# A change to a kernel

A Trainium2 kernel in raw Bass. Each change is traced through the code before it is run; then its result is given, and at the end why.

## The inputs

The reference program's inputs, by name, type and shape:

~~~text
x: float32 [8, 256, 256]
ctx_1024: float32 [8, 256, 256]
mask_Bx1x1xS2_if1: int32 [8, 1, 1, 256]
g_xattn: float32 [2]
g_ffn: float32 [2]
L0_xattn_Wq: float32 [256, 256]
L0_xattn_Wk: float32 [256, 256]
L0_xattn_Wv: float32 [256, 256]
L0_xattn_Wo: float32 [256, 256]
L0_ffn_Wg: float32 [256, 8]
L0_ffn_bg: float32 [8]
L0_ffn_W1: float32 [8, 256, 1024]
L0_ffn_b1: float32 [8, 1024]
L0_ffn_W2: float32 [8, 1024, 256]
L0_ffn_b2: float32 [8, 256]
L1_xattn_Wq: float32 [256, 256]
L1_xattn_Wkv: float32 [256, 512]
L1_xattn_Wp: float32 [256, 256]
L1_xattn_bp: float32 [256]
L1_xattn_ln_g: float32 [16]
L1_xattn_ln_b: float32 [16]
L1_ffn_wqkv: float32 [2, 256, 1536]
L1_ffn_q_scale: float32 [2, 64]
L1_ffn_k_scale: float32 [2, 64]
L1_ffn_wo: float32 [2, 512, 256]
L1_ffn_ln_g: float32 [2, 256]
L1_ffn_ln_b: float32 [2, 256]
L1_ffn_w1: float32 [2, 256, 1364]
L1_ffn_b1: float32 [2, 1364]
L1_ffn_w2: float32 [2, 682, 256]
L1_ffn_b2: float32 [2, 256]
~~~

## The kernel

This version passes the check below. Parts that the changes do not touch are left out, as marked.

~~~python
from contextlib import ExitStack
import concourse.bass as bass
from concourse import mybir
ALU = mybir.AluOpType
LOG_EXP = "natural_log_exp_and_others"
ACT = mybir.ActivationFunctionType
AX = mybir.AxisListType
F32 = mybir.dt.float32
BF16 = mybir.dt.bfloat16
I32 = mybir.dt.int32
P = 128
B, S, D = 8, 256, 256
T = B * S
C = D // P
W = 2 * S
PAIRS = T // W
TT = W // P
NT = T // P
E, FF = 8, 1024
FC = FF // P
# ... lines 21 to 23 left out
H2, D2 = 8, 64
INNER = H2 * D2
DEPTH = 2
HID = int(D * 4 * 2 / 3)
HC = -(-HID // P)
# ... lines 29 to 35 stand in the diff
        self.sem = stack.enter_context(nc.semaphore(name))
        self.per = per
    def at(self, step, k):
        return step * self.per + (self.per + k)
    def before(self, step, k):
        return step * self.per + k
def start_ahead(engine, signals):
    for s in signals:
        engine.sem_inc(s.sem, s.per)
def spread(ap, n, at):
    shape = list(ap.shape)
    shape.insert(at, n)
    return ap.unsqueeze(at).to_broadcast(shape)
def attend_linear(nc, io, sh):
    with ExitStack() as st:
        def sb(name, shape, dt=F32):
            return st.enter_context(nc.sbuf_tensor("a_" + name, shape, dt))
        def pb(name):
            return st.enter_context(nc.psum_tensor("a_" + name, [P, 512], F32))
        def sig(name, per):
            return Signal(st, nc, "a_" + name, per)
# ... lines 57 to 62 left out
        squares = sb("squares", [P, C, W])
# ... lines 64 to 69 left out
        zeros = sb("zeros", [P, D])
# ... lines 71 to 73 left out
        ps_o, ps_logit = pb("ps_o"), pb("ps_logit")
        loaded = st.enter_context(nc.semaphore("a_loaded"))
        zeroed = st.enter_context(nc.semaphore("a_zeroed"))
        waited = st.enter_context(nc.semaphore("a_waited"))
        eps_set = st.enter_context(nc.semaphore("a_eps_set"))
        slots_zeroed = st.enter_context(nc.semaphore("a_slots_zeroed"))
        gates = st.enter_context(nc.semaphore("a_gates"))
# ... lines 81 to 86 left out
        centred_done = sig("centred_done", 2)
        squared = sig("squared", 2)
        logged = sig("logged", 2)
        rstd_done = sig("rstd_done", 2)
# ... lines 91 to 94 left out
        added = sig("added", C)
        logit_ready = sig("logit_ready", 1)
        logit_done = sig("logit_done", 1)
        weights = [(wkv, io["L0_Wkv"]), (wq, io["L0_Wq"]), (wo, io["L0_Wo"]), (wg, io["Wg"])]
# ... lines 99 to 102 left out
        with nc.Block() as block:
# ... lines 104 to 124 left out
            def _(pe):
                start_ahead(pe, [norm_ready, kv_ready, ktv_ready, q_ready, o_ready, logit_ready])
                pe.wait_ge(loaded, nloads)
                mean256 = sh["mat"]("mean256")
# ... lines 129 to 252 left out
                                            spread(sh["mat"]("heads16"), 2 * C, 1), ALU.mult).then_inc(ktv_masked.sem, 1)
# ... lines 254 to 263 left out
def route(nc, io, sh):
    with ExitStack() as st:
        def sb(name, shape, dt=F32):
            return st.enter_context(nc.sbuf_tensor("r_" + name, shape, dt))
# ... lines 268 to 275 left out
        first = sb("first", [P, E + 1])
        base = sb("base", [P, E])
# ... lines 278 to 329 left out
                nc.tensor.matmul(ps_before[:, 0:NT * E], sh["mat"]("before"), rhs, start=True, stop=True)
                nc.tensor.matmul(ps_total[:, 0:NT * E], sh["mat"]("ones"), rhs, start=True, stop=True).then_inc(counted, 1)
# ... lines 332 to 339 left out
def experts(nc, io, sh):
    with ExitStack() as st:
        def sb(name, shape, dt=F32):
            return st.enter_context(nc.sbuf_tensor("m_" + name, shape, dt))
        def pb(name):
            return st.enter_context(nc.psum_tensor("m_" + name, [P, 512], F32))
        def sem(name):
            return st.enter_context(nc.semaphore("m_" + name))
        U = UNROLL
# ... lines 349 to 357 left out
        ps_t = pb("ps_t")
# ... lines 359 to 362 left out
        turned = Signal(st, nc, "m_turned", U)
        turned_copied = Signal(st, nc, "m_turned_copied", U)
        hid_ready = Signal(st, nc, "m_hid_ready", U * FC)
        gelu_done = Signal(st, nc, "m_gelu_done", U * FC)
# ... lines 367 to 398 left out
                            mm = nc.tensor.transpose(ps_t[:, c * P:(c + 1) * P], xr[u][:, c * P:(c + 1) * P], sh["mat"]("ident"))
# ... lines 400 to 439 left out
def attend_heads(nc, io, sh):
    with ExitStack() as st:
        def sb(name, shape, dt=F32):
            return st.enter_context(nc.sbuf_tensor("h_" + name, shape, dt))
        def pb(name):
            return st.enter_context(nc.psum_tensor("h_" + name, [P, 512], F32))
        def sig(name, per):
            return Signal(st, nc, "h_" + name, per)
        G = 2 * D1
        HC1 = P // D1
        UNITS = 2 * C
        STEPS = UNITS * HC1
        BATCH = HC1 // 2
        RING = 2 * BATCH
        LAG_T, LAG_V = 2, 3
# ... lines 455 to 458 left out
        ones = sb("ones", [P, 2, G])
# ... lines 460 to 463 left out
        centred, squares = sb("centred", [P, C, W]), sb("squares", [P, C, W])
        log, rstd, normed = sb("log", [P, W]), sb("rstd", [P, W]), sb("normed", [P, C, W])
        hlog = [sb(f"hlog{i}", [P, W]) for i in range(2)]
        sq = [sb(f"sq{i}", [P, W]) for i in range(2)]
# ... lines 468 to 472 left out
        peak = sb("peak", [P, 3, 2])
        prob = [sb(f"prob{i}", [P, 2, S]) for i in range(3)]
        probT = [sb(f"probT{i}", [P, 2, S]) for i in range(RING)]
        rsum = sb("rsum", [P, 2, S])
        oT = sb("oT", [P, C, W])
        ps_s = [pb(f"ps_s{i}") for i in range(3)]
        ps_t = [pb(f"ps_t{i}") for i in range(2)]
        ps_o, ps_sum = pb("ps_o"), pb("ps_sum")
# ... lines 481 to 486 left out
        waited = st.enter_context(nc.semaphore("h_waited"))
# ... lines 488 to 491 left out
        centred_done = sig("centred_done", 1)
        squared = sig("squared", 1)
        logged = sig("logged", 1)
        rstd_done = sig("rstd_done", 1)
        normed_done = sig("normed_done", 1)
        v_ready = sig("v_ready", 2)
        v_copied = sig("v_copied", 2)
        proj_ready = sig("proj_ready", 4)
# ... lines 500 to 505 left out
        s_ready = sig("s_ready", STEPS)
        peaked = sig("peaked", STEPS)
        exp_done = sig("exp_done", 2 * STEPS)
        t_ready = sig("t_ready", STEPS)
        t_copied = sig("t_copied", STEPS)
        pv_ready = sig("pv_ready", STEPS // BATCH)
        summed = sig("summed", UNITS)
        o_done = sig("o_done", UNITS)
        out_ready = sig("out_ready", C)
        added = sig("added", C)
# ... lines 516 to 522 left out
        with nc.Block() as block:
# ... lines 524 to 544 left out
            def _(pe):
# ... lines 546 to 549 left out
                mean256, mean16, ident = sh["mat"]("mean256"), sh["mat"]("mean16"), sh["mat"]("ident")
                with pe.Fori(0, PAIRS) as i:
# ... lines 552 to 570 left out
                    def project(g):
# ... lines 572 to 575 left out
                        for c in range(C):
                            w, of = (wkv, ctx) if g < 2 else (wq, normed)
# ... lines 578 to 599 left out
                    def tick(s):
# ... lines 601 to 623 left out
                        if s >= LAG_V and (s - LAG_V) % BATCH == BATCH - 1:
                            n = s - LAG_V - (BATCH - 1)
                            c, b = unit(n)
                            odd, half = n % HC1 // BATCH, n // HC1 % 2
# ... lines 628 to 704 left out
            def _(dve):
# ... lines 706 to 726 left out
                    then(nc.vector.tensor_scalar(k_scale[:, h, :], cols[:, 2:4], sh["mat"]("mean16")[:, h * D1:h * D1 + 1],
                                                 float(D1), ALU.mult, ALU.mult))
                then(nc.vector.tensor_scalar(bias[:], cols[:, 0:2], tanh[:, 2:3], None, ALU.mult))
                nc.vector.tensor_scalar(wp[:], wp[:], tanh[:, 2:3], None, ALU.mult).then_inc(prepared, 1)
                with dve.Fori(0, PAIRS) as i:
# ... lines 732 to 746 left out
                    def tick(s):
# ... lines 748 to 756 left out
                        if s > LAG_V and (s - LAG_V) % HC1 == HC1 - 1:
                            u = (s - LAG_V) // HC1
                            c, b = unit(u * HC1)
                            half = slice(u % 2 * S, (u % 2 + 1) * S)
# ... lines 761 to 772 left out
def load_attention_weights(engine, io, weights, one):
    engine.dma_start(weights["wqkv"][:], io["F_wqkv"][one].rearrange("l (c p) n -> p (l c) n", p=P)).then_inc(weights["attention_in"], 16)
    engine.dma_start(weights["scales"][:], io["F_scales"][one].rearrange("l p n -> p (l n)")).then_inc(weights["attention_in"], 16)
def load_output_weights(engine, io, weights, one):
    engine.dma_start(weights["wo"][:], io["F_wo"][one].rearrange("l (c p) n -> p (l c) n", p=P)).then_inc(weights["output_in"], 16)
def load_feed_weights(engine, io, weights, one):
    full = HID - HL
    for to, of in [(weights["cols"][:], io["F_cols"][one].rearrange("l p n -> p (l n)")),
                   (weights["w1"][:], io["F_w1"][one].rearrange("l (c p) n -> p (l c) n", p=P)),
                   (weights["w2"][:, 0:HC - 1, :], io["F_w2"][one, 0:full, :].rearrange("l (c p) n -> p (l c) n", p=P)),
                   (weights["w2"][0:HL, HC - 1, :], io["F_w2"][one, full:HID, :].rearrange("l p n -> p (l n)"))]:
        engine.dma_start(to, of).then_inc(weights["feed_in"], 16)
def start_layers(nc, io, sh):
    with ExitStack() as st:
        def sig(name):
            return Signal(st, nc, "y_" + name, 2)
        centred, squares = ([st.enter_context(nc.sbuf_tensor(f"y_{n}{i}", [P, C, W], F32)) for i in range(2)]
# ... lines 790 to 794 left out
        centred_done, y_done = sig("centred_done"), sig("y_done")
        squared, logged, rstd_done = sig("squared"), sig("logged"), sig("rstd_done")
# ... lines 797 to 799 left out
        with nc.Block() as block:
# ... lines 801 to 805 left out
            def _(pe):
                start_ahead(pe, [mean_ready, var_ready])
                mean256 = sh["mat"]("mean256")
# ... lines 809 to 820 left out
            def _(dve):
                start_ahead(dve, [centred_done, y_done])
                with dve.Fori(0, PAIRS // 2) as i:
# ... lines 824 to 828 left out
                    for n in range(2):
                        dve.wait_ge(rstd_done.sem, rstd_done.at(i, n + 1))
                        nc.vector.tensor_tensor(y_all[:, :, tokens(i, n)], centred[n][:], spread(rstd[n][:], C, 1),
                                                ALU.mult).then_inc(y_done.sem, 1)
            @block.scalar
            def _(act):
                start_ahead(act, [squared, logged, rstd_done])
                with act.Fori(0, PAIRS // 2) as i:
                    for n in range(2):
                        act.wait_ge(centred_done.sem, centred_done.at(i, n + 1))
                        nc.scalar.activation(squares[n][:], centred[n][:], ACT.Square).then_inc(squared.sem, 1)
                    for n in range(2):
                        act.wait_ge(var_ready.sem, var_ready.at(i, n + 1))
                        nc.scalar.activation(log[n][:], ps_var[n][:], ACT.Ln, bias=sh["eps"][:]).then_inc(logged.sem, 1)
                        act.wait_ge(logged.sem, logged.at(i, n + 1))
                        nc.scalar.activation(rstd[n][:], log[n][:], ACT.Exp, scale=-0.5).then_inc(rstd_done.sem, 1)
def local_layers(nc, io, sh):
    with ExitStack() as st:
        def sb(name, shape, dt=F32):
            return st.enter_context(nc.sbuf_tensor("l_" + name, shape, dt))
        def pb(name):
            return st.enter_context(nc.psum_tensor("l_" + name, [P, 512], F32))
        def sem(name):
            return st.enter_context(nc.semaphore("l_" + name))
        def sig(name, per):
            return Signal(st, nc, "l_" + name, per)
# ... lines 855 to 881 stand in the diff
        ps_s = [pb(f"ps_s{i}") for i in range(3)]
        ps_t = [pb(f"ps_t{i}") for i in range(2)]
        ps_o = [pb(f"ps_o{i}") for i in range(2)]
# ... lines 885 to 891 stand in the diff
        v_copied = sig("v_copied", TT)
        proj_ready = sig("proj_ready", 2 * QC)
# ... lines 894 to 900 stand in the diff
        cos_done = sig("cos_done", 2 * QC)
        sin_done = sig("sin_done", 2 * QC)
        rope_sum = sig("rope_sum", 2 * QC)
        rope_even = sig("rope_even", QC)
        rope_done = sig("rope_done", 2 * QC)
        s_ready = sig("s_ready", STEPS)
        peaked = sig("peaked", STEPS)
        exp_done = sig("exp_done", 2 * STEPS)
        t_ready = sig("t_ready", STEPS)
# ... lines 910 to 915 stand in the diff
        added = sig("added", C)
        norm_ready = sig("norm_ready", 2)
        centred_done = sig("centred_done", 1)
        squared = sig("squared", 1)
        logged = sig("logged", 1)
        rstd_done = sig("rstd_done", 1)
# ... lines 922 to 925 left out
        gelu_done = sig("gelu_done", HC)
        hid_done = sig("hid_done", HC)
        ff_ready = sig("ff_ready", C)
        grown = sig("grown", C)
# ... lines 930 to 932 left out
        def now_y(i, c):
            return y_all[:, c, bass.ds(i * W, W)]
        def two(ap):
            return ap.rearrange("p (b t) -> p b t", b=2)
        def t_copied(n, step):
            s = t_odd if n % 2 else t_even
            return s.sem, s.at(step, n // 2 + 1)
        with nc.Block() as block:
# ... lines 941 to 961 stand in the diff
                        for t in range(TT):
                            pe.wait_ge(v_copied.sem, v_copied.at(i, t - 1))
                            for c in range(C):
# ... lines 965 to 977 stand in the diff
                        else:
                            pe.wait_ge(floored.sem, floored.at(i, g - 1))
                        nc.tensor.matmul(ps_o[g % 2][:], heads64, sq[g % 2][:], start=True, stop=True).then_inc(length_ready.sem, 1)
                    def front_qk(i, o_free, norm_variance=None):
                        for g in range(2 * QC):
                            pe.wait_ge(sq_done.sem, sq_done.at(i, g - 1))
                            for c in range(C):
                                mm = nc.tensor.matmul(ps_t[g % 2][:], wqkv[:, c, g * P:(g + 1) * P], hT[:, c, :],
# ... lines 986 to 995 stand in the diff
                        def tick(s):
                            if s < STEPS:
                                b, h = s // H2, s % H2
# ... lines 999 to 1008 stand in the diff
                                mm.then_inc(s_ready.sem, 1)
                            if LAG_T <= s < STEPS + LAG_T:
                                n = s - LAG_T
                                if n < 2:
                                    pe.wait_ge(sq_done.sem, sq_done.at(i, 2 * QC))
# ... lines 1014 to 1016 left out
                                for k in range(3):
                                    mm = nc.tensor.transpose(ps_t[n % 2][:, k * P:(k + 1) * P], prob[n % 3][:, k * P:(k + 1) * P], ident)
                                mm.then_inc(t_ready.sem, 1)
                            if s > LAG_V and (s - LAG_V) % 2:
                                n = s - LAG_V - 1
                                b, h, bank = n // H2, n % H2, ps_o[n // 2 % 2]
                                pe.wait_ge(o_done.sem, o_done.at(i, n // 2 - 1))
                                pe.wait_ge(*t_copied(n, i))
                                pe.wait_ge(*t_copied(n + 1, i))
                                for of_ones in range(2):
                                    for k in range(2):
                                        for j in range(2):
                                            w = ones[:] if of_ones else V[:, 2 * b + k, (h + j) * D2:(h + j + 1) * D2]
                                            mm = nc.tensor.matmul(bank[j * D2:(j + 1) * D2, of_ones * S + k * P:(of_ones + 1) * S], w,
# ... lines 1031 to 1037 stand in the diff
                        for m in range(C):
                            for c in range(QC):
                                mm = nc.tensor.matmul(ps_o[m][:], wo[:, c, m * P:(m + 1) * P], oT[:, c, :],
                                                      start=(c == 0), stop=(c == QC - 1))
                            mm.then_inc(out_ready.sem, 1)
# ... lines 1043 to 1045 left out
                        for c in range(C):
                            mm = nc.tensor.matmul(ps_g[:], mean256, h_ff[:, c, :], start=(c == 0), stop=(c == C - 1))
                        mm.then_inc(norm_ready.sem, 1)
                        def norm_variance():
                            pe.wait_ge(squared.sem, squared.at(i, 1))
                            for c in range(C):
                                mm = nc.tensor.matmul(ps_g[:], mean256, squares[:, c, :], start=(c == 0), stop=(c == C - 1))
                            mm.then_inc(norm_ready.sem, 1)
                        if last:
                            norm_variance()
# ... lines 1056 to 1062 stand in the diff
                            m = hrows(j)
                            pe.wait_ge(gelu_done.sem, gelu_done.at(i, j - 1))
                            for c in range(C):
                                mm = nc.tensor.matmul(ps_t[j % 2][0:m, :], w1[:, c, HID + j * P:HID + j * P + m], h2[:, c, :],
                                                      start=(c == 0), stop=(c == C - 1))
                            mm.then_inc(g_ready.sem, 1)
                            pe.wait_ge(hid_done.sem, hid_done.at(i, j - 1))
                            for c in range(C):
                                mm = nc.tensor.matmul(ps_s[j % 2][0:m, :], w1[:, c, j * P:j * P + m], h2[:, c, :],
                                                      start=(c == 0), stop=(c == C - 1))
                            mm.then_inc(a_ready.sem, 1)
                        if not last:
                            pe.wait_ge(floored.sem, floored.at(i + 1, 2 * QC))
                        for m in range(C):
                            for j in range(HC):
                                n = hrows(j)
                                if m == 0:
                                    pe.wait_ge(hid_done.sem, hid_done.at(i, j + 1))
                                mm = nc.tensor.matmul(ps_o[m][:], w2[0:n, j, m * P:(m + 1) * P], hid[0:n, j, :],
                                                      start=(j == 0), stop=(j == HC - 1))
# ... lines 1083 to 1098 stand in the diff
                        act.sem_inc(waited, 1)
                        nc.scalar.copy(to[:, 0, :], now_y(pair, 0))
                        late = two(to[:, 1, :])[:, :, 1:S]
                        nc.scalar.copy(late, two(now_y(pair, 1))[:, :, 0:S - 1]).then_inc(signal.sem, 1)
                    def front_v(i):
                        for t in range(TT):
                            act.wait_ge(v_ready.sem, v_ready.at(i, t + 1))
                            nc.scalar.copy(V[:, t, :], ps_s[t % 2][:]).then_inc(v_copied.sem, 1)
                    def length(i, g):
                        act.wait_ge(floored.sem, floored.at(i, g + 1))
                        nc.scalar.activation(ln[g % 2][:], fl[g % 2][:], ACT.Ln).then_inc(ln_done.sem, 1)
                        act.wait_ge(ln_done.sem, ln_done.at(i, g + 1))
                        act.wait_ge(rope_done.sem, rope_done.at(i, g - 1))
                        nc.scalar.activation(rn[g % 2][:], ln[g % 2][:], ACT.Exp, scale=-0.5).then_inc(rn_done.sem, 1)
# ... lines 1113 to 1121 stand in the diff
                                length(i, g - 1)
                            if g in between:
                                between[g]()
                        length(i, 2 * QC - 1)
                    def body(pair, last):
                        i = l * PAIRS + pair
                        nc.scalar.preload_act_table_set(LOG_EXP)
                        if not last:
                            act.wait_ge(proj_ready.sem, proj_ready.at(i, 2 * QC))
                            shift(hT, pair + 1, shifted)
                        def tick(s):
                            if s < STEPS:
                                act.wait_ge(peaked.sem, peaked.at(i, s + 1))
# ... lines 1135 to 1148 stand in the diff
                        if not last:
                            front_v(i + 1)
                        def norm_squares():
                            act.wait_ge(centred_done.sem, centred_done.at(i, 1))
                            nc.scalar.activation(squares[:], centred[:], ACT.Square).then_inc(squared.sem, 1)
                        def norm_deviation():
                            act.wait_ge(norm_ready.sem, norm_ready.at(i, 2))
                            nc.scalar.activation(log[:], ps_g[:], ACT.Ln, bias=sh["eps"][:]).then_inc(logged.sem, 1)
                            act.wait_ge(logged.sem, logged.at(i, 1))
                            nc.scalar.activation(rstd[:], log[:], ACT.Exp, scale=-0.5).then_inc(rstd_done.sem, 1)
                        def norm_scale():
                            act.wait_ge(weights["feed_in"], l * (16 * FEED_LOADS) + 16 * FEED_LOADS)
                            act.wait_ge(normed_done.sem, normed_done.at(i, 1))
                            for c in range(C):
                                nc.scalar.activation(h2[:, c, :], normed[:, c, :], ACT.Identity, scale=cols[:, c:c + 1],
# ... lines 1164 to 1170 left out
                        for j in range(HC):
                            m = hrows(j)
                            act.wait_ge(g_ready.sem, g_ready.at(i, j + 1))
                            act.wait_ge(hid_done.sem, hid_done.at(i, j - 1))
                            nc.scalar.activation(gelu[j % 2][0:m, :], ps_t[j % 2][0:m, :], ACT.Gelu,
                                                 bias=cols[0:m, 6 + HC + j:7 + HC + j]).then_inc(gelu_done.sem, 1)
# ... lines 1177 to 1182 stand in the diff
                        body(pair, last=False)
                    body(PAIRS - 1, last=True)
            @block.gpsimd
            def _(pool):
                start_ahead(pool, [rope_sum, rope_even, rope_done])
                with pool.Fori(0, DEPTH * PAIRS) as i:
                    for g in range(2 * QC):
                        pool.wait_ge(sin_done.sem, sin_done.at(i, g + 1))
                        nc.gpsimd.tensor_tensor(tc[g % 2][:], ta[g % 2][:], tb[g % 2][:], ALU.add).then_inc(rope_sum.sem, 1)
                        pool.wait_ge(rope_sum.sem, rope_sum.at(i, g + 1))
                        pool.wait_ge(rn_done.sem, rn_done.at(i, g + 1))
                        if g < QC:
                            nc.gpsimd.tensor_tensor(qT[:, g, :], tc[g % 2][:], rn[g % 2][:], ALU.mult).then_inc(rope_done.sem, 1)
                        else:
                            for odd in range(2):
                                rows = slice(odd * D2, (odd + 1) * D2)
                                done = rope_done if odd else rope_even
                                nc.gpsimd.tensor_tensor(kT[odd][rows, g - QC, :], tc[g % 2][rows, :], rn[g % 2][rows, :],
                                                        ALU.mult).then_inc(done.sem, 1)
# ... lines 1202 to 1254 stand in the diff
                            nc.vector.tensor_tensor(now_y(pair, m), ps_o[m][:], now_y(pair, m), ALU.add).then_inc(added.sem, 1)
                        dve.wait_ge(norm_ready.sem, norm_ready.at(i, 1))
                        nc.vector.tensor_tensor(centred[:], h_ff[:], spread(ps_g[:], C, 1), ALU.subtract).then_inc(centred_done.sem, 1)
                        def normalise():
                            dve.wait_ge(rstd_done.sem, rstd_done.at(i, 1))
                            nc.vector.tensor_tensor(normed[:], centred[:], spread(rstd[:], C, 1), ALU.mult).then_inc(normed_done.sem, 1)
# ... lines 1261 to 1264 left out
                        dve.wait_ge(weights["feed_in"], l * (16 * FEED_LOADS) + 16 * FEED_LOADS)
                        for j in range(HC):
                            m = hrows(j)
                            dve.wait_ge(a_ready.sem, a_ready.at(i, j + 1))
                            dve.wait_ge(gelu_done.sem, gelu_done.at(i, j + 1))
                            nc.vector.scalar_tensor_tensor(hid[0:m, j, :], ps_s[j % 2][0:m, :], cols[0:m, 6 + j:7 + j],
                                                           gelu[j % 2][0:m, :], ALU.add, ALU.mult).then_inc(hid_done.sem, 1)
                        for m in range(C):
# ... lines 1273 to 1281 stand in the diff
                    body(PAIRS - 1, last=True)
    with ExitStack() as st:
        final = st.enter_context(nc.semaphore("e_final"))
        sent = st.enter_context(nc.semaphore("e_sent"))
        x_all, y_all = sh["x"], sh["y"]
        with nc.Block() as block:
            @block.vector
            def _(dve):
                for n in range(4):
                    part = (slice(None), slice(None), slice(n * W, (n + 1) * W))
                    nc.vector.scalar_tensor_tensor(x_all[part], y_all[part], sh["tanh"][:, 3:4], x_all[part],
                                                   ALU.mult, ALU.add).then_inc(final, 1)
# ... lines 1294 to 1299 left out
def build(nc, io):
    with ExitStack() as st:
        def sb(name, shape, dt=F32):
            return st.enter_context(nc.sbuf_tensor(name, shape, dt))
        const = sb("const", [P, len(CONST), P])
        sh = {
            "const": const,
            "mat": lambda name: const[:, CONST[name], :],
            "small": sb("small_sb", [P, SMALL]),
            "tanh": sb("tanh_gates", [P, 4]),
            "slot": sb("slot_of_token", [P, NT], I32),
# ... lines 1311 to 1324 left out
        sh["layer_weights"] = {
            "wqkv": sb("wqkv", [P, C, 3 * INNER]), "wo": sb("wo", [P, INNER // P, D]),
            "w1": sb("w1", [P, C, 2 * HID]), "w2": sb("w2", [P, HC, D]),
            "scales": sb("scales", [P, 2]),
            "cols": sb("cols", [P, 6 + 2 * HC]),
            "attention_in": st.enter_context(nc.semaphore("attention_weights_in")),
            "output_in": st.enter_context(nc.semaphore("output_weights_in")),
            "feed_in": st.enter_context(nc.semaphore("feed_weights_in")),
        }
        start_layers(nc, io, sh)
        local_layers(nc, io, sh)
def constants():
    import numpy as np
# ... lines 1338 to 1354 stand in the diff
    small[:, 0:E] = np.arange(E, 0, -1)
    small[:, E:E + NT] = P * np.arange(NT)
    small[:, E + NT:E + NT + SLOTS] = np.arange(SLOTS)
    f = np.float32
    half_idx = np.arange(0, D2, 2, dtype=f)
    inv_freq = f(1.0) / f(10000.0) ** (half_idx / f(D2))
    t = np.arange(S, dtype=f)
    freqs = t[:, None] * inv_freq[None, :]
    base = (half_idx + f(0.4 * D2)) / f(1.4 * D2)
    power = (t - f(S // 2)) / f(64.0)
# ... lines 1365 to 1374 stand in the diff
def kernel(**inputs):
    import numpy as np
    import concourse.bacc as bacc
    from concourse.bass_utils import run_bass_kernel_spmd
    a = {k: np.asarray(v) for k, v in inputs.items()}
    def turned(x):
        return np.ascontiguousarray(x.reshape(T, C, P).transpose(2, 1, 0))
    def chunks(v):
        n = -(-v.shape[0] // P)
        out = np.zeros((n * P,), v.dtype)
        out[:v.shape[0]] = v
        return out.reshape(n, P).T
    def per_head(v):
        return np.tile(v, P // v.shape[0])[:, None]
    def layer_cols(l):
        b1 = a["L1_ffn_b1"][l]
        return np.concatenate([chunks(a["L1_ffn_ln_g"][l]), chunks(a["L1_ffn_ln_b"][l]), chunks(a["L1_ffn_b2"][l]),
                               chunks(b1[:HID]), chunks(b1[HID:])], axis=1)
    arrays = {
# ... lines 1394 to 1397 left out
        "gates": np.tile(np.concatenate([a["g_xattn"][0:1], a["g_ffn"][0:1], a["g_xattn"][1:2], a["g_ffn"][1:2]])[None], (P, 1)),
# ... lines 1399 to 1410 left out
    io = {k: nc.dram_tensor(k, v.shape, mybir.dt.from_np(v.dtype), kind="ExternalInput").ap() for k, v in arrays.items()}
    io["out"] = nc.dram_tensor("out", (P, C, T), F32, kind="ExternalOutput").ap()
# ... lines 1413 to 1416 left out
~~~

## The check

Each version is built for the chip and then run in the instruction-level simulator with its race detector on. The run must end, and the outputs must be finite and agree with the reference within bounds. A version can fail by a data race, a semaphore race, a deadlock, NaN or inf, wrong values, a read of memory that it has not written, or a refusal by the build. The simulator fills memory that was never written with NaN and refuses most reads of bytes that still belong to an earlier tile.

## Change 1, to the kernel above

~~~diff
--- before.py
+++ after.py
@@ -29,7 +29,7 @@
 HL = HID - (HC - 1) * P
 EPS = 1e-5
 CONST = {n: i for i, n in enumerate(
-    ["ident", "mean256", "mean16", "heads16", "before", "ones", "rotate", "heads64"])}
+    ["ident", "mean256", "mean16", "heads16", "before", "ones", "heads64"])}
 SMALL = 8 + 16 + SLOTS
 class Signal:
     def __init__(self, stack, nc, name, per):
@@ -855,27 +855,27 @@
         QC = INNER // P
         STEPS = 2 * H2
         LAG_T, LAG_V = 2, 5
+        TURN = 16 * 4
         RING = 6
         PW = 3 * P
         weights = sh["layer_weights"]
         wqkv, scales, wo, w1, w2, cols = (weights[n] for n in ("wqkv", "scales", "wo", "w1", "w2", "cols"))
-        turn = [sb(f"turn{i}", [P, P]) for i in range(2)]
         tables = sb("tables", [P, 4, S])
-        mask16 = sb("mask16", [P, 2 * S], BF16)
+        mask16 = sb("mask16", [P, PW], BF16)
         ident16 = sb("ident16", [P, P], BF16)
         hT, h_ff = sb("hT", [P, C, W]), sb("h_ff", [P, C, W])
         centred, squares = sb("centred", [P, C, W]), sb("squares", [P, C, W])
         log, rstd, normed, h2 = sb("log", [P, W]), sb("rstd", [P, W]), sb("normed", [P, C, W]), sb("h2", [P, C, W])
         V = sb("V", [P, TT, INNER])
-        raw, sq, fl, ln, rn, ta, tb, tc = (
-            [sb(f"{n}{i}", [P, W]) for i in range(2)] for n in ("raw", "sq", "fl", "ln", "rn", "ta", "tb", "tc"))
+        raw, turned, sq, fl, ln, rn, ta, tb, tc = (
+            [sb(f"{n}{i}", [P, W]) for i in range(2)] for n in ("raw", "turned", "sq", "fl", "ln", "rn", "ta", "tb", "tc"))
         qT = sb("qT", [P, QC, W])
         kT = [sb(f"kT{i}", [P, QC, W]) for i in range(2)]
         ones = sb("ones", [P, D2])
         peak = sb("peak", [P, 3, 2])
         prob = [sb(f"prob{i}", [P, PW]) for i in range(3)]
         probT = [sb(f"probT{i}", [P, PW]) for i in range(RING)]
-        rsum = sb("rsum", [P, 2, S])
+        lsum, rsum = sb("lsum", [P, S]), sb("rsum", [P, 2, S])
         oT = sb("oT", [P, QC, W])
         gelu = [sb(f"gelu{i}", [P, W]) for i in range(2)]
         hid = sb("hid", [P, HC, W])
@@ -885,7 +885,7 @@
         ps_g = pb("ps_g")
         tables_in = sem("tables_in")
         zeroed, mask_done = sem("zeroed"), sem("mask_done")
-        turn_scaled, waited = sem("turn_scaled"), sem("waited")
+        waited = sem("waited")
         shifted = sig("shifted", 1)
         shifted_ff = sig("shifted_ff", 1)
         v_ready = sig("v_ready", TT)
@@ -894,7 +894,7 @@
         raw_done = sig("raw_done", 2 * QC)
         sq_done = sig("sq_done", 2 * QC)
         length_ready = sig("length_ready", 2 * QC)
-        turned = sig("turned", 2 * QC)
+        turned_in = sig("turned_in", 2 * QC * TURN)
         floored = sig("floored", 2 * QC)
         ln_done = sig("ln_done", 2 * QC)
         rn_done = sig("rn_done", 2 * QC)
@@ -910,6 +910,7 @@
         t_even = sig("t_even", STEPS // 2)
         t_odd = sig("t_odd", STEPS // 2)
         pv_ready = sig("pv_ready", STEPS // 2)
+        sum_logged = sig("sum_logged", STEPS // 2)
         summed = sig("summed", STEPS // 2)
         o_done = sig("o_done", STEPS // 2)
         out_ready = sig("out_ready", C)
@@ -941,21 +942,29 @@
             @block.sync
             def _(sp):
                 sp.dma_start(tables[:], io["rope"]).then_inc(tables_in, 16)
-                sp.dma_start(squares[:, 0, :], io["mask"]).then_inc(tables_in, 16)
-                with sp.Fori(1, DEPTH) as l:
-                    sp.wait_ge(cos_done.sem, cos_done.at(l * PAIRS, 0))
-                    sp.wait_ge(proj_ready.sem, proj_ready.at(l * PAIRS, 0))
-                    load_attention_weights(sp, io, weights, bass.ds(l, 1))
-                    sp.wait_ge(out_ready.sem, out_ready.at(l * PAIRS, 0))
-                    load_output_weights(sp, io, weights, bass.ds(l, 1))
-                    sp.wait_ge(grown.sem, grown.at(l * PAIRS, 0))
-                    load_feed_weights(sp, io, weights, bass.ds(l, 1))
+                sp.dma_start(squares[:, 0, 0:PW], io["mask"]).then_inc(tables_in, 16)
+                start_ahead(sp, [turned_in])
+                half = D2 // 2
+                for l in range(DEPTH):
+                    if l:
+                        sp.wait_ge(raw_done.sem, raw_done.at(l * PAIRS, 0))
+                        load_attention_weights(sp, io, weights, slice(l, l + 1))
+                        sp.wait_ge(out_ready.sem, out_ready.at(l * PAIRS, 0))
+                        load_output_weights(sp, io, weights, slice(l, l + 1))
+                        sp.wait_ge(grown.sem, grown.at(l * PAIRS, 0))
+                        load_feed_weights(sp, io, weights, slice(l, l + 1))
+                    with sp.Fori(l * PAIRS, (l + 1) * PAIRS) as i:
+                        for g in range(2 * QC):
+                            sp.wait_ge(raw_done.sem, raw_done.at(i, g + 1))
+                            sp.wait_ge(sin_done.sem, sin_done.at(i, g - 1))
+                            for to in range(0, P, half):
+                                of = to + half if to % D2 == 0 else to - half
+                                sp.dma_start(turned[g % 2][to:to + half, :], raw[g % 2][of:of + half, :]).then_inc(turned_in.sem, 16)
             @block.tensor
             def _(pe):
-                start_ahead(pe, [v_ready, proj_ready, length_ready, turned, s_ready, t_ready, pv_ready,
+                start_ahead(pe, [v_ready, proj_ready, length_ready, s_ready, t_ready, pv_ready,
                                  out_ready, norm_ready, g_ready, a_ready, ff_ready])
                 mean256, heads64, ident = sh["mat"]("mean256"), sh["mat"]("heads64"), sh["mat"]("ident")
-                pe.wait_ge(mask_done, 1)
                 with pe.Fori(0, DEPTH) as l:
                     def front_v(i):
                         pe.wait_ge(shifted.sem, shifted.at(i, 1))
@@ -965,13 +974,7 @@
                                 mm = nc.tensor.matmul(ps_s[t % 2][:], hT[:, c, t * P:(t + 1) * P], wqkv[:, c, 2 * INNER:],
                                                       start=(c == 0), stop=(c == C - 1))
                             mm.then_inc(v_ready.sem, 1)
-                    def rope(i, g, o_free):
-                        pe.wait_ge(raw_done.sem, raw_done.at(i, g + 1))
-                        if g < 2:
-                            pe.wait_ge(v_copied.sem, v_copied.at(i, TT))
-                        else:
-                            pe.wait_ge(sin_done.sem, sin_done.at(i, g - 1))
-                        nc.tensor.matmul(ps_s[g % 2][:], turn[g // QC][:], raw[g % 2][:], start=True, stop=True).then_inc(turned.sem, 1)
+                    def length(i, g, o_free):
                         pe.wait_ge(sq_done.sem, sq_done.at(i, g + 1))
                         if g < 2:
                             pe.wait_ge(*o_free)
@@ -986,10 +989,10 @@
                                                       start=(c == 0), stop=(c == C - 1))
                             mm.then_inc(proj_ready.sem, 1)
                             if g:
-                                rope(i, g - 1, o_free)
+                                length(i, g - 1, o_free)
                             if g == 1 and norm_variance:
                                 norm_variance()
-                        rope(i, 2 * QC - 1, o_free)
+                        length(i, 2 * QC - 1, o_free)
                     def body(pair, last):
                         i = l * PAIRS + pair
                         pe.wait_ge(rope_done.sem, rope_done.at(i, 2 * QC))
@@ -999,10 +1002,10 @@
                                 c = h // 2
                                 pe.wait_ge(exp_done.sem, exp_done.at(i, 2 * (s - 2)))
                                 bank = ps_s[s % 3]
-                                nc.tensor.matmul(bank[:], ident16[:], mask16[:], start=True, stop=False, skip_group_check=True)
+                                nc.tensor.matmul(bank[:, 0:PW], ident16[:], mask16[:], start=True, stop=False, skip_group_check=True)
                                 for w in range(2):
                                     n = (w + 1) * P
-                                    mm = nc.tensor.matmul(bank[:, w * 2 * P:w * 2 * P + n],
+                                    mm = nc.tensor.matmul(bank[:, w * P:w * P + n],
                                                           qT[:, c, b * S + w * P:b * S + (w + 1) * P],
                                                           kT[h % 2][:, c, b * S:b * S + n],
                                                           start=False, stop=True, skip_group_check=True)
@@ -1031,7 +1034,7 @@
                                                                   probT[(n + j) % RING][:, k * S:S + k * P],
                                                                   start=(k == 0), stop=(k == 1))
                                 mm.then_inc(pv_ready.sem, 1)
-                        for s in range(STEPS + LAG_V):
+                        for s in range(STEPS + LAG_V + 1):
                             tick(s)
                         pe.wait_ge(o_done.sem, o_done.at(i, STEPS // 2))
                         pe.wait_ge(weights["output_in"], l * 16 + 16)
@@ -1056,7 +1059,7 @@
                         else:
                             front_qk(i + 1, (added.sem, added.at(i, C)), norm_variance)
                             pe.wait_ge(sq_done.sem, sq_done.at(i + 1, 2 * QC))
-                            pe.wait_ge(sin_done.sem, sin_done.at(i + 1, 2 * QC))
+                            pe.wait_ge(v_copied.sem, v_copied.at(i + 1, TT))
                         pe.wait_ge(weights["feed_in"], l * (16 * FEED_LOADS) + 16 * FEED_LOADS)
                         pe.wait_ge(h2_done.sem, h2_done.at(i, C))
                         for j in range(HC):
@@ -1083,16 +1086,16 @@
                             mm.then_inc(ff_ready.sem, 1)
                     first = l * PAIRS
                     pe.wait_ge(weights["attention_in"], l * 32 + 32)
-                    pe.wait_ge(turn_scaled, l * 2 + 2)
                     front_v(first)
                     front_qk(first, (grown.sem, grown.at(first, 0)))
+                    pe.wait_ge(mask_done, 1)
                     with pe.Fori(0, PAIRS - 1) as pair:
                         body(pair, last=False)
                     body(PAIRS - 1, last=True)
             @block.scalar
             def _(act):
                 start_ahead(act, [shifted, shifted_ff, v_copied, raw_done, sq_done, exp_done, t_odd, squared, h2_done,
-                                  gelu_done, ln_done, rn_done, logged, rstd_done])
+                                  gelu_done, ln_done, rn_done, logged, rstd_done, sum_logged, summed])
                 act.wait_ge(zeroed, 1)
                 with act.Fori(0, DEPTH) as l:
                     def shift(to, pair, signal):
@@ -1113,9 +1116,10 @@
                     def front_qk(i, between={}):
                         for g in range(2 * QC):
                             act.wait_ge(proj_ready.sem, proj_ready.at(i, g + 1))
-                            act.wait_ge(turned.sem, turned.at(i, g - 1))
+                            act.wait_ge(turned_in.sem, turned_in.at(i, (g - 1) * TURN))
                             act.wait_ge(cos_done.sem, cos_done.at(i, g - 1))
-                            nc.scalar.copy(raw[g % 2][:], ps_t[g % 2][:]).then_inc(raw_done.sem, 1)
+                            nc.scalar.activation(raw[g % 2][:], ps_t[g % 2][:], ACT.Identity,
+                                                 scale=scales[:, g // QC:g // QC + 1]).then_inc(raw_done.sem, 1)
                             act.wait_ge(length_ready.sem, length_ready.at(i, g - 1))
                             nc.scalar.activation(sq[g % 2][:], ps_t[g % 2][:], ACT.Square).then_inc(sq_done.sem, 1)
                             if g:
@@ -1135,14 +1139,21 @@
                                 act.wait_ge(t_ready.sem, t_ready.at(i, s - 2))
                                 for w in range(2):
                                     n = (w + 1) * P
-                                    nc.scalar.activation(prob[s % 3][:, w * P:w * P + n], ps_s[s % 3][:, w * 2 * P:w * 2 * P + n],
+                                    nc.scalar.activation(prob[s % 3][:, w * P:w * P + n], ps_s[s % 3][:, w * P:w * P + n],
                                                          ACT.Exp, bias=peak[:, s % 3, w:w + 1]).then_inc(exp_done.sem, 1)
                             n = s - LAG_T
                             if 0 <= n < STEPS and n % 2:
                                 act.wait_ge(t_ready.sem, t_ready.at(i, n + 1))
                                 act.wait_ge(pv_ready.sem, pv_ready.at(i, (n - RING) // 2 + 1))
                                 nc.scalar.copy(probT[n % RING][:], ps_t[1][:, 0:PW]).then_inc(t_odd.sem, 1)
-                        for s in range(STEPS + LAG_V):
+                            if s > LAG_V + 1 and (s - LAG_V) % 2 == 0:
+                                q = (s - LAG_V) // 2 - 1
+                                act.wait_ge(pv_ready.sem, pv_ready.at(i, q + 1))
+                                nc.scalar.activation(lsum[:], ps_o[q % 2][:, S:2 * S], ACT.Ln).then_inc(sum_logged.sem, 1)
+                                act.wait_ge(sum_logged.sem, sum_logged.at(i, q + 1))
+                                act.wait_ge(o_done.sem, o_done.at(i, q - 1))
+                                nc.scalar.activation(rsum[:, q % 2, :], lsum[:], ACT.Exp, scale=-1.0).then_inc(summed.sem, 1)
+                        for s in range(STEPS + LAG_V + 1):
                             tick(s)
                         act.wait_ge(added.sem, added.at(i, C))
                         shift(h_ff, pair, shifted_ff)
@@ -1177,6 +1188,7 @@
                     nc.scalar.preload_act_table_set(LOG_EXP)
                     act.wait_ge(grown.sem, grown.at(l * PAIRS, 0))
                     shift(hT, 0, shifted)
+                    act.wait_ge(weights["attention_in"], l * 32 + 32)
                     front_v(l * PAIRS)
                     front_qk(l * PAIRS)
                     with act.Fori(0, PAIRS - 1) as pair:
@@ -1202,53 +1214,53 @@
                                 pool.wait_ge(done.sem, done.at(i, g + 1 if odd else g - QC + 1))
             @block.vector
             def _(dve):
-                start_ahead(dve, [floored, cos_done, sin_done, peaked, t_even, summed, o_done, added, centred_done,
+                start_ahead(dve, [floored, cos_done, sin_done, peaked, t_even, o_done, added, centred_done,
                                   normed_done, hid_done, grown])
+                nc.vector.memset(two(hT[:, 1, :])[:, :, 0:1], 0.0)
+                nc.vector.memset(two(h_ff[:, 1, :])[:, :, 0:1], 0.0).then_inc(zeroed, 1)
                 nc.vector.memset(ones[:], 1.0)
                 for odd in range(2):
                     nc.vector.memset(kT[odd][(1 - odd) * D2:(2 - odd) * D2, :, :], 0.0)
-                nc.vector.memset(two(hT[:, 1, :])[:, :, 0:1], 0.0)
-                nc.vector.memset(two(h_ff[:, 1, :])[:, :, 0:1], 0.0).then_inc(zeroed, 1)
                 dve.wait_ge(tables_in, 32)
                 nc.vector.tensor_copy(ident16[:], sh["mat"]("ident"))
-                nc.vector.tensor_copy(mask16[:], squares[:, 0, :]).then_inc(mask_done, 1)
+                nc.vector.tensor_copy(mask16[:], squares[:, 0, 0:PW]).then_inc(mask_done, 1)
                 with dve.Fori(0, DEPTH) as l:
                     def front(i, normalise=None):
                         for g in range(2 * QC):
                             n = g // QC
                             dve.wait_ge(rope_done.sem, rope_done.at(i, g - 1))
                             dve.wait_ge(raw_done.sem, raw_done.at(i, g + 1))
-                            nc.vector.scalar_tensor_tensor(two(ta[g % 2][:]), two(raw[g % 2][:]), scales[:, n:n + 1],
-                                                           spread(tables[:, 2 * n, :], 2, 1), ALU.mult, ALU.mult).then_inc(cos_done.sem, 1)
+                            nc.vector.tensor_tensor(two(ta[g % 2][:]), two(raw[g % 2][:]), spread(tables[:, 2 * n, :], 2, 1),
+                                                    ALU.mult).then_inc(cos_done.sem, 1)
                             if g == 1 and normalise:
                                 normalise()
                             dve.wait_ge(length_ready.sem, length_ready.at(i, g + 1))
                             dve.wait_ge(ln_done.sem, ln_done.at(i, g - 1))
                             nc.vector.tensor_scalar(fl[g % 2][:], ps_o[g % 2][:], 1e-24, 2.0 ** 16, ALU.max, ALU.mult).then_inc(floored.sem, 1)
-                            dve.wait_ge(turned.sem, turned.at(i, g + 1))
-                            nc.vector.tensor_tensor(two(tb[g % 2][:]), two(ps_s[g % 2][:]), spread(tables[:, 2 * n + 1, :], 2, 1),
+                            dve.wait_ge(turned_in.sem, turned_in.at(i, (g + 1) * TURN))
+                            nc.vector.tensor_tensor(two(tb[g % 2][:]), two(turned[g % 2][:]), spread(tables[:, 2 * n + 1, :], 2, 1),
                                                     ALU.mult).then_inc(sin_done.sem, 1)
                     def body(pair, last):
                         i = l * PAIRS + pair
                         def tick(s):
                             if s < STEPS:
                                 dve.wait_ge(s_ready.sem, s_ready.at(i, s + 1))
-                                nc.vector.tensor_reduce(peak[:, s % 3, :], two(ps_s[s % 3][:]), AX.X, ALU.max,
-                                                        negate=True).then_inc(peaked.sem, 1)
+                                for w in range(2):
+                                    op = nc.vector.tensor_reduce(peak[:, s % 3, w:w + 1], ps_s[s % 3][:, w * P:(2 * w + 1) * P],
+                                                                 AX.X, ALU.max, negate=True)
+                                op.then_inc(peaked.sem, 1)
                             n = s - LAG_T
                             if 0 <= n < STEPS and n % 2 == 0:
                                 dve.wait_ge(t_ready.sem, t_ready.at(i, n + 1))
                                 dve.wait_ge(pv_ready.sem, pv_ready.at(i, (n - RING) // 2 + 1))
                                 nc.vector.tensor_copy(probT[n % RING][:], ps_t[0][:, 0:PW]).then_inc(t_even.sem, 1)
-                            if s > LAG_V and (s - LAG_V) % 2:
-                                q = (s - LAG_V) // 2
+                            if s > LAG_V + 1 and (s - LAG_V) % 2 == 0:
+                                q = (s - LAG_V) // 2 - 1
                                 b, c, bank = q // QC, q % QC, ps_o[q % 2]
-                                dve.wait_ge(pv_ready.sem, pv_ready.at(i, q + 1))
-                                nc.vector.reciprocal(rsum[:, q % 2, :], bank[:, S:2 * S]).then_inc(summed.sem, 1)
                                 dve.wait_ge(summed.sem, summed.at(i, q + 1))
                                 nc.vector.tensor_tensor(oT[:, c, b * S:(b + 1) * S], bank[:, 0:S], rsum[:, q % 2, :],
                                                         ALU.mult).then_inc(o_done.sem, 1)
-                        for s in range(STEPS + LAG_V):
+                        for s in range(STEPS + LAG_V + 1):
                             tick(s)
                         for m in range(C):
                             dve.wait_ge(out_ready.sem, out_ready.at(i, m + 1))
@@ -1273,9 +1285,6 @@
                             dve.wait_ge(ff_ready.sem, ff_ready.at(i, m + 1))
                             nc.vector.scalar_tensor_tensor(now_y(pair, m), ps_o[m][:], cols[:, 4 + m:5 + m], now_y(pair, m),
                                                            ALU.add, ALU.add).then_inc(grown.sem, 1)
-                    dve.wait_ge(weights["attention_in"], l * 32 + 32)
-                    for n in range(2):
-                        nc.vector.tensor_scalar(turn[n][:], sh["mat"]("rotate"), scales[:, n:n + 1], None, ALU.mult).then_inc(turn_scaled, 1)
                     front(l * PAIRS)
                     with dve.Fori(0, PAIRS - 1) as pair:
                         body(pair, last=False)
@@ -1338,17 +1347,10 @@
     p = np.arange(P)
     same16 = p[:, None] // D1 == p[None, :] // D1
     same64 = p[:, None] // D2 == p[None, :] // D2
-    half = D2 // 2
-    rotate = np.zeros((P, P), np.float32)
-    for m in range(P):
-        if m % D2 < half:
-            rotate[m + half, m] = -1.0
-        else:
-            rotate[m - half, m] = 1.0
     mats = {
         "ident": np.eye(P), "mean256": np.full((P, P), 1.0 / D), "mean16": same16 / D1,
         "heads16": same16 / float(D1) ** 0.5, "before": p[:, None] < p[None, :], "ones": np.ones((P, P)),
-        "rotate": rotate, "heads64": same64,
+        "heads64": same64,
     }
     consts = np.stack([np.asarray(mats[n], np.float32) for n in CONST], axis=1)
     small = np.zeros((P, SMALL), np.float32)
@@ -1365,10 +1367,11 @@
     decay = base[None, :] ** power[:, None]
     wide = [np.tile(np.concatenate([a, a], axis=1).T, (P // D2, 1)) for a in (np.cos(freqs), np.sin(freqs), decay)]
     cos, sin, decay = wide
+    sin = np.where(p[:, None] % D2 < D2 // 2, -sin, sin)
     rope = np.stack([cos * decay * f(8 * 256), sin * decay * f(8 * 256), cos / decay * f(256), sin / decay * f(256)],
                     axis=1).astype(f)
     q, k = np.arange(P)[:, None], np.arange(S)[None, :]
-    first = np.where(k <= q, 0.0, -1e30)
+    first = np.where(k <= q, 0.0, -1e30)[:, :P]
     second = np.where((k <= q + P) & (k >= q), 0.0, -1e30)
     mask = np.concatenate([first, second], axis=1).astype(f)
     return {"consts": consts, "small": small, "rope": rope, "mask": mask}
~~~

### Trace

1. Hunks, in the diff's order.
- `CONST` and `mats` lose "rotate".
- `TURN = 16 * 4` is new; the two `turn` matrices go; `mask16` narrows from 512 to 384 columns; the SBUF pair `turned` and the tile `lsum` are new.
- Semaphore `turn_scaled` goes; `turned` becomes `turned_in` (per 512); `sum_logged` is new.
- Sync: a Python loop over layers; four partition-block DMAs per `g` from `raw` to `turned`.
- Tensor: `rope` becomes `length`, without the rotation matmul in `ps_s`; the score bank shrinks to 384 columns; one more tick; waits move.
- Scalar: `raw` is scaled; the softmax sum becomes Ln then Exp.
- Vector: memsets reordered; cos and sin products changed; `peak` from two reductions; the reciprocal goes.
- Constants: sin carries the sign; the mask is 384 wide.

2. Constants: S=256, W=512, PAIRS=4, DEPTH=2, INNER=512, so QC=4, 2*QC=8 and STEPS=16. `turned_in` per is 8*64=512. The `to` loop gives 0, 32, 64, 96: four DMAs of 16, which is TURN.

3. Rotation values: is the sign right? The old matrix gave -raw[m+32] for m%64<32 and +raw[m-32] otherwise. The new `of` takes to+32 for 0 and 64, to-32 for 32 and 96, and `np.where(... < D2 // 2, -sin, sin)` supplies the sign before `rope` is stacked. The scale, formerly in `turn` and in the cos product, now sits in `raw`, which feeds both products. `sq` still squares the unscaled `ps_t`. Values agree.

4. `scales` for ACT: `act.wait_ge(weights["attention_in"], l * 32 + 32)` is added before `front_qk`. The layer 1 reload waits `raw_done.at(4, 0)`, hence all layer 0 raw writes, each after its projection. The removed `proj_ready` wait is covered by that.

5. Score layout: window 0 uses columns 0:128, window 1 uses 128:384. Mask matmul, score matmul, `peak`, exp and the DRAM mask (128+256) all use this split. `ident16`, `ones` and the zeroed `kT` halves precede `mask_done`, which PE now awaits before the first body. The first `peak` reduction carries no increment, but VectorE is strict FIFO and the second carries it.

6. Removed `ps_s` use: who frees `ps_s` for the feed-forward matmul? `v_copied.at(i + 1, TT)` is added. For the scores of the first pair, `rope_done` leads back through `raw_done` to ACT, which performs the V copies first. Closed.

7. Extra tick: s runs 0 to 21. PE's PV fires at s=6..20 with n=0..14. ACT and DVE fire at s=7,9,..,21 with q=0..7, eight increments, matching STEPS//2. Ln reads bank q%2 after `pv_ready` q+1; Exp waits `sum_logged`; DVE waits `summed`; PE refills the bank for q+2 after `o_done.at(i, q+1)`, which includes q. `rsum[q % 2]` is guarded by `o_done.at(i, q - 1)`. `lsum` is single, and Ln(q+1) follows Exp(q) on ACT's strict FIFO queue. The sums are positive, so Ln stays finite.

8. Deadlock around the turn: DVE at g needs DMA group g; sync needs raw(g) and sin(g-2); ACT's raw(g) needs groups through g-2 and cos(g-2). At g=0 the waits fall to the previous step's last-but-one group. At g=7 nothing newer is asked for. Layer 1's sync loop begins after `grown.at(4,0)`, which ACT also awaits. No cycle.

9. Does the count in `turned_in` identify a DMA group? DVE reads `turned[g % 2]` after `turned_in.at(i, (g + 1) * TURN)`. In step 0 with g=1 the threshold is 512+128=640. Group 2 may be issued once `raw_done.at(0, 3)` and `sin_done.at(0, 1)` hold.
- raw(2) on ACT waits `turned_in.at(0, 64)` (group 0 only), `cos_done` 1 and projection 2. sin(0) needs group 0 only.
- ACT performs length(0) between raw(1) and raw(2), needing floored(0), which DVE issues before its sin wait.
- Nothing here needs group 1 complete. So groups 1 and 2 can be in flight together, eight DMAs on one semaphore.

10. Can group 2's increments meet 640? The Trainium skill, "DMA: Bandwidth & Descriptors", says that completion is not FIFO per issuing engine, and that with two DMAs in flight on one semaphore the later one's early engine completions can fill the earlier one's count. It further says HWDGE writes the remaining 16-k at once. With 32 partitions k is 16 here, yet engines still finish independently. With 576 after group 0, 640 can be reached by, say, 60 increments of group 1 and 4 of group 2. Sync has no wait on `turned_in` at all, so no line separates the groups.

11. Middle trip, g=4: DVE waits base+320 while group 5 is issuable after raw(5), whose wait is `turned_in.at(i, 256)`, through group 3. The same overlap. At g=7 the successor is group 0 of the next step, whose raw(0) waits only for seven groups of the previous step; other chains (the sin(7) dependency through `rope_done`) separate it in the body. The overlap thus exists for g=0 to 6 in every step.

12. Consequences: DVE may read part of `turned[1]` before group 1 has landed, and ACT's raw(g+2), guarded by `(g + 1) * TURN`, may overwrite bytes that group g still reads. Those data hazards follow from the ambiguous wait.

13. Timing: does ACT's work hide the window? Between raw(g) and raw(g+1) ACT runs a Square, Ln and Exp of 512 columns, roughly 0.6 µs each plus the raw write. That is near the ~2 µs fixed DMA cost, before four issues; overlap is near, and no ordering excludes it.

14. Further point: `start_ahead(sp, [turned_in])` raises the semaphore to 512 before the first DMA, while the same page asks for 0 at first DMA use. Whether the build checks that is not visible. The SBUF total cannot be formed from the printed lines; net growth is about 3.75 KiB.

15. Weighing: layout, signs, PSUM reuse and tick counts hold. The `turned_in` waits do not: increments of different DMA groups can meet one threshold, with no line keeping them apart. The expected failure is a semaphore race, with a data race on `turned` or `raw` as its shadow. The doubt is whether the detector takes same-queue DMAs as ordered.

Verdict before the run: it fails with a semaphore race (chance of passing: 24 in 100).

### Result

The version was refused by the build.

~~~text
AssertionError: ran out of SBUF while allocating tensor l_hid (dt.float32[128, 6, 512]); need 12288B, have 9600B (base=219744, top=229344)
  line 1416, in kernel: build(nc, io)
  line 1344, in build: local_layers(nc, io, sh)
  line 881, in local_layers: hid = sb("hid", [P, HC, W])
  line 848, in sb: return st.enter_context(nc.sbuf_tensor("l_" + name, shape, dt))
~~~

## Trying a fix

The build stops at `hid`: 6 × 512 × 4 = 12288 bytes per partition, while top 229344 minus base 219744 leaves 9600, so 2688 are missing. Pair `turned` adds 4096 and `lsum` 1024; `mask16` gives back 256, the `turn` pair 1024 and the "rotate" constant 512. Net growth is 3328, against 640 spare before. `turned` sets it off. A repair must free 2688 bytes, more than `lsum` holds. `tb` can receive the turned rows and be multiplied in place. That replaces a tile with an equal one, but each group must then wait until Pool has read `tb` two groups earlier: `rope_sum`, not `sin_done`. The landing of each group must also be certain before the in-place product, so sync waits for the earlier groups' full count, closing the shared-count gap of steps 9 and 10.

~~~diff
--- before.py
+++ after.py
@@ -868,6 +868,6 @@
         log, rstd, normed, h2 = sb("log", [P, W]), sb("rstd", [P, W]), sb("normed", [P, C, W]), sb("h2", [P, C, W])
         V = sb("V", [P, TT, INNER])
-        raw, turned, sq, fl, ln, rn, ta, tb, tc = (
-            [sb(f"{n}{i}", [P, W]) for i in range(2)] for n in ("raw", "turned", "sq", "fl", "ln", "rn", "ta", "tb", "tc"))
+        raw, sq, fl, ln, rn, ta, tb, tc = (
+            [sb(f"{n}{i}", [P, W]) for i in range(2)] for n in ("raw", "sq", "fl", "ln", "rn", "ta", "tb", "tc"))
         qT = sb("qT", [P, QC, W])
         kT = [sb(f"kT{i}", [P, QC, W]) for i in range(2)]
@@ -957,8 +957,9 @@
                         for g in range(2 * QC):
                             sp.wait_ge(raw_done.sem, raw_done.at(i, g + 1))
-                            sp.wait_ge(sin_done.sem, sin_done.at(i, g - 1))
+                            sp.wait_ge(rope_sum.sem, rope_sum.at(i, g - 1))
+                            sp.wait_ge(turned_in.sem, turned_in.at(i, g * TURN))
                             for to in range(0, P, half):
                                 of = to + half if to % D2 == 0 else to - half
-                                sp.dma_start(turned[g % 2][to:to + half, :], raw[g % 2][of:of + half, :]).then_inc(turned_in.sem, 16)
+                                sp.dma_start(tb[g % 2][to:to + half, :], raw[g % 2][of:of + half, :]).then_inc(turned_in.sem, 16)
             @block.tensor
             def _(pe):
@@ -1239,5 +1240,5 @@
                             nc.vector.tensor_scalar(fl[g % 2][:], ps_o[g % 2][:], 1e-24, 2.0 ** 16, ALU.max, ALU.mult).then_inc(floored.sem, 1)
                             dve.wait_ge(turned_in.sem, turned_in.at(i, (g + 1) * TURN))
-                            nc.vector.tensor_tensor(two(tb[g % 2][:]), two(turned[g % 2][:]), spread(tables[:, 2 * n + 1, :], 2, 1),
+                            nc.vector.tensor_tensor(two(tb[g % 2][:]), two(tb[g % 2][:]), spread(tables[:, 2 * n + 1, :], 2, 1),
                                                     ALU.mult).then_inc(sin_done.sem, 1)
                     def body(pair, last):
~~~

Dropping `turned` frees 4096 bytes: 13696 remain before `hid`, and 1408 after it. `rope_sum.at(i, g - 1)` covers Pool's last read of the same `tb`, and it follows that group's sine product. The new `turned_in` wait places every group's increments after those already counted, so thresholds are unambiguous, and neither wait closes a cycle. Remaining risks are the start count of 512 on a DMA semaphore, the single `lsum`, and faults that the refusal hid. A pass is more likely than not. Chance of passing: 74 in 100.

The patched version failed with a data race.

~~~text
RaceCondition: Single-core race (core 0)
WRITE(l_lsum) without proper synchronization with prior op READ(l_lsum) which is Activation instruction #762, but this WRITE is only synchronized with Activation instructions through #761.
Prior Instruction I-4447 : ACT Activation wait:S[l_o_done]>=R[Activation_tmp_4397] out=[dt.float32@l_rsum_set:[[512, 128], [1, 256]]] in=[dt.float32@l_lsum_set:[[256, 128], [1, 256]], 0, -1, 0] func=ActivationFunctionType.Exp  update:S[l_summed]++1
Current Instruction I-4454 : ACT Activation wait:S[l_pv_ready]>=R[Activation_tmp_4451] out=[dt.float32@l_lsum_set:[[256, 128], [1, 256]]] in=[dt.float32@l_ps_o1_set+256:[[512, 128], [1, 256]], 0, 1, 0] func=ActivationFunctionType.Ln  update:S[l_sum_logged]++1
~~~

### A second try, on top of the first

The first fault is gone: the build passes, and a race that the refusal hid now shows. The message sets two Activation instructions against each other. The prior one, #762, is the Exp that reads `lsum`, writes `rsum` and raises `l_summed`; the current one is the next group's Ln, which overwrites `lsum` from `ps_o1`. Ln waits `pv_ready.at(i, q + 1)`, but PE's path to that increment never passes through the previous Exp, so the WRITE is ordered only through #761. Step 7 relied on ACT's queue order, which the check does not take as completion. The single `lsum` of the change set this off. With `lsum` kept single, the repair must make Ln wait for the previous Exp's completion. `summed.at(i, q)` counts exactly that, also across steps at q=0; doubling the tile would still need such a guard.

~~~diff
--- before.py
+++ after.py
@@ -1151,4 +1151,5 @@
                                 q = (s - LAG_V) // 2 - 1
                                 act.wait_ge(pv_ready.sem, pv_ready.at(i, q + 1))
+                                act.wait_ge(summed.sem, summed.at(i, q))
                                 nc.scalar.activation(lsum[:], ps_o[q % 2][:, S:2 * S], ACT.Ln).then_inc(sum_logged.sem, 1)
                                 act.wait_ge(sum_logged.sem, sum_logged.at(i, q + 1))
~~~

Each Ln now starts after every earlier Exp has completed, so no read of `lsum` is open when it is overwritten. The awaited increment belongs to an instruction earlier in ACT's own program, so no cycle arises, and at step 0 with q=0 the start count of 8 meets the wait. `rsum` stays guarded by `o_done`, and space is unchanged. The remaining risk is a fault later in the body or in the reload for layer 1. Chance of passing: 77 in 100.

The patched version passed the check.

The run confirms that the patched version passes the check; it was not run on a chip. The patch cures the shortage and the `lsum` hazard, and no longer lets the DMAs of successive rope groups be in flight together. No run tested the `turned_in` wait alone. Try 2's "never passes through the previous Exp" is false at q=0 of later steps, where `o_done` leads back to it. "doubling the tile would still need such a guard" is false too: PE's `o_done` wait already covers Exp(q-2).

## Why change 1 failed

The allocator's limit decides this: all SBUF tensors live at `hid` must fit a partition together, and in this kernel the layer weights and activations are live with it. Before the change, 640 bytes to spare protected the allocation.

The second fault follows another rule: the check does not take ACT's queue order as completion, so an overwrite there must be ordered after the completion of the last read. Step 7 named only the queue for the single `lsum`. PE's `o_done` wait before group q reaches back to Exp(q-2), which is enough for a buffer used in turn by two groups and one group short for a single one. Before the change there was no Ln of the softmax sum and no `lsum`: DVE wrote the reciprocal straight into `rsum[:, q % 2, :]`, which alternates between two halves.

On a chip. The build refuses this version, so no program exists and nothing reaches a chip.

The trace in hindsight. Step 14 went wrong: "net growth is about 3.75 KiB". The growth is 3328 bytes; the 512 bytes of "rotate" were missed. That slip did not hide the refusal: the step never set the growth against the space left in a partition. Step 15 and the verdict expected a semaphore race, where the build refuses first.

A sufficient lower bound could be formed. The printed `local_layers` tiles before `hid` total 132888 bytes. The printed layer weights and `const` add 37104, and `x_all` and `y_all`, likely C by T going by their use, add 32768. With the 16 KiB DMA scratch that the Trainium skill's SBUF page reserves, this is 219144. Adding `hid` gives 231432, above 224 KiB (229376), before any unprinted tile.

Step 7 closed `lsum` with "Ln(q+1) follows Exp(q) on ACT's strict FIFO queue". The run of try 1 shows that the check asks for more.

Steps 9 and 10 found a further fault by reading: successive DMA groups share `turned_in`. No run shows it, since try 1 already put a wait between the groups. In the patched version each group is issued only after the earlier groups' full count, so a later increment is ordered after those that a wait counted.

To carry over. When a change adds SBUF tiles to a kernel that already holds weights, activations and scratch together, add up the printed tiles in bytes with the 16 KiB DMA reserve. A lower bound that passes 224 KiB settles the matter even when some allocations are not printed. For each new tile that is written more than once, name the wait, chain of waits or explicit drain that orders each overwrite after the last read of the same bytes, even when one engine does both; a single-buffered tile needs this one group sooner than a pair.
